# A change to a kernel

A Trainium2 kernel in Tile for eight cores. Each change is traced through the code before it is run; then its result is given, and at the end why.

## The inputs

From the reference program:

~~~python
kernel_name = 'mk_decoder_preln_d1_seqx_r8_2707fd'
~~~

The reference program's inputs, by name, type and shape, before any split over the cores:

~~~text
x: bfloat16 [16, 128, 256]
fside_S2_0: bfloat16 [128]
ctx_2048: bfloat16 [16, 128, 256]
L0_attn_W_Q: bfloat16 [16, 256, 128]
L0_attn_b_Q: bfloat16 [16, 128]
L0_attn_W_K: bfloat16 [16, 256, 128]
L0_attn_b_K: bfloat16 [16, 128]
L0_attn_W_V: bfloat16 [16, 256, 128]
L0_attn_b_V: bfloat16 [16, 128]
L0_attn_W_O: bfloat16 [16, 128, 256]
L0_attn_b_O: bfloat16 [256]
L0_xattn_k: bfloat16 [16, 256]
L0_ffn_gate_w: bfloat16 [16, 256]
L0_ffn_expert_gate_up: bfloat16 [16, 352, 256]
L0_ffn_expert_down: bfloat16 [16, 256, 176]
L0_ffn_shared_gate_up: bfloat16 [1408, 256]
L0_ffn_shared_down: bfloat16 [256, 704]
L0_ffn_shared_gate_vec: bfloat16 [1, 256]
~~~

## The kernel

This version passes the check below.

~~~python
from contextlib import ExitStack
import ml_dtypes
import numpy as np
import concourse.bass as bass
from concourse import mybir
BF = mybir.dt.bfloat16
F32 = mybir.dt.float32
ACT = mybir.ActivationFunctionType
ALU = mybir.AluOpType
AX = mybir.AxisListType
BFN = ml_dtypes.bfloat16
AXES = ("core_a", "core_b", "hbm")
EPS = 1e-5
GROUP = [list(range(8))]
def input_shard_spec():
    return {
        "x": (AXES, None, None),
        "ctx_2048": (AXES, None, None),
        "L0_ffn_expert_gate_up": (AXES, None, None),
        "L0_ffn_shared_gate_up": (AXES, None),
        "L0_ffn_expert_down": (None, AXES, None),
        "L0_ffn_shared_down": (AXES, None),
    }
def _tables():
    f = np.arange(64)
    inv = 1.0 / 10000.0 ** (2 * f / 128.0)
    ang = np.outer(inv, np.arange(128))
    s0 = 128.0 ** -0.25
    cos, sin = np.tile(np.cos(ang) * s0, (2, 2)), np.tile(np.sin(ang) * s0, (2, 2))
    rope = np.concatenate([cos, sin, -sin, cos], 1)
    ident = np.eye(128)
    q = np.arange(128) % 64
    mask_a = np.where(np.arange(64)[None, :] <= q[:, None], 0.0, -1e30)
    mask_b = np.where(np.arange(128)[None, :] <= 64 + q[:, None], 0.0, -1e30)
    bd = np.kron(np.eye(16), np.ones((8, 8)))
    z = np.zeros((128, 184))
    for b in range(2):
        for j in range(8):
            z[b * 64 + j * 8:b * 64 + j * 8 + 8, 56 + b * 64 + j] = 1.0
    const = np.concatenate([ident, mask_a, mask_b, bd, z, rope], 1)
    ex = np.kron(np.eye(16), np.ones((1, 8)))
    return const.astype(BFN), ex.astype(BFN)
def kernel(tc, ins, outs):
    nc = tc.nc
    out = outs[0]
    x, ctxi, fside = ins["x"], ins["ctx_2048"], ins["fside_S2_0"]
    WQ, WK, WV, WO = (ins["L0_attn_W_" + s] for s in "QKVO")
    bQ, bK, bV, bO = (ins["L0_attn_b_" + s] for s in "QKVO")
    kx = ins["L0_xattn_k"]
    gw, egu, edn = ins["L0_ffn_gate_w"], ins["L0_ffn_expert_gate_up"], ins["L0_ffn_expert_down"]
    sgu, sdn, svec = ins["L0_ffn_shared_gate_up"], ins["L0_ffn_shared_down"], ins["L0_ffn_shared_gate_vec"]
    const_np, ex_np = _tables()
    const_d = nc.inline_tensor(const_np, name="const_tab")
    exp_d = nc.inline_tensor(ex_np, name="exp_tab")
    kpad_d = nc.dram_tensor("kpad_d", [16, 384], BF)
    sy, pe, ve, sc, gp = nc.sync, nc.tensor, nc.vector, nc.scalar, nc.gpsimd
    with ExitStack() as es:
        P1 = es.enter_context(tc.tile_pool(name="p1", bufs=1))
        W = es.enter_context(tc.tile_pool(name="work", bufs=2))
        PS = es.enter_context(tc.tile_pool(name="ps", bufs=2, space=bass.MemoryType.PSUM))
        xnat = P1.tile([128, 2, 256], BF, name="xnat")
        sy.dma_start(out=xnat[:], in_=x[:, :, :].rearrange("b q c -> q b c"))
        NC = const_np.shape[1]
        const = P1.tile([128, 632], BF, name="const")
        sc.dma_start(out=const[:], in_=const_d[:, 0:632])
        ident = const[:, 0:128]
        mask_a = const[:, 128:192]
        mask_b = const[:, 192:320]
        bd = const[:, 320:448]
        zsel = const[:, 448:632]
        brow2 = P1.tile([8, 2, 256], BF, name="brow2")
        for i, bsrc in enumerate((bQ, bK)):
            sc.dma_start(out=brow2[:, i, :], in_=bsrc[:, :].rearrange("(a b) d -> a (b d)", b=2))
        kf = P1.tile([16, 256], BF, name="kf")
        sc.dma_start(out=kf[:], in_=kx[:, :])
        ropet = P1.tile([128, 1024], BF, name="ropet")
        sc.dma_start(out=ropet[:], in_=const_d[:, 632:1656])
        rope = ropet[:].rearrange("p (e c t) -> p e c t", e=2, c=2)
        kz = P1.tile([16, 384], BF, name="kz")
        gp.memset(kz[:], 0.0)
        gp.tensor_copy(out=kz[:, 0:256], in_=kf[:, 255::-1])
        gp.dma_start(out=kpad_d[:, :], in_=kz[:])
        wqk = [P1.tile([128, 2, 2, 4, 128], BF, name=f"wqk{g}", tag=f"wqk{g}") for g in range(4)]
        wq, wk = [w[:, 0] for w in wqk], [w[:, 1] for w in wqk]
        wv = [P1.tile([128, 4, 2, 128], BF, name=f"wv{g}") for g in range(4)]
        w1r = P1.tile([88, 8, 256], BF, name="w1r", tag="w1r")
        s1r = P1.tile([88, 2, 256], BF, name="s1r")
        def ldqk(dst, src, g):
            for k in range(2):
                sy.dma_start(out=dst[g][:, k],
                             in_=src[g * 4:(g + 1) * 4].rearrange("n (p k) d -> k p n d", k=2)[k])
        def ldv(g):
            sy.dma_start(out=wv[g][:].rearrange("p n k d -> p n (k d)"),
                         in_=WV[g * 4:(g + 1) * 4].rearrange("n (p k) d -> p n (k d)", k=2))
        for h in range(2):
            for g in (2 * h, 2 * h + 1):
                ldqk(wq, WQ, g)
                ldqk(wk, WK, g)
            if h == 0:
                brow = P1.tile([16, 128], BF, name="brow")
                sy.dma_start(out=brow[:], in_=bV[:, :])
            if h == 1:
                w2sh = P1.tile([32, 3520], BF, name="w2sh", tag="x1r")
                sy.dma_start(out=w2sh[:, 0:2816].rearrange("p (e i) -> p e i", e=16),
                             in_=edn[:, :, :].rearrange("e p i -> p e i"))
                sy.dma_start(out=w2sh[:, 2816:3520], in_=sdn[:, :])
                sy.dma_start(out=w1r[:], in_=egu[:, :, :].rearrange("e r c -> (e r) c").rearrange("(a p) c -> p a c", p=88))
                sy.dma_start(out=s1r[:], in_=sgu[:, :].rearrange("(a p) c -> p a c", p=88))
            ldv(2 * h)
            ldv(2 * h + 1)
        cx = P1.tile([128, 2, 256], BF, name="cx")
        xres = P1.tile([128, 2, 256], BF, name="xres")
        for dst, src in ((cx, ctxi), (xres, x)):
            for b in range(2):
                sy.dma_start(out=dst[b * 64:(b + 1) * 64], in_=src[b].rearrange("(t q) c -> q t c", t=2))
        fs = P1.tile([128, 2], BF, name="fs")
        for b in range(2):
            sy.dma_start(out=fs[b * 64:(b + 1) * 64, :], in_=fside[:].rearrange("(t q) -> q t", t=2))
        wo = P1.tile([128, 16, 256], BF, name="wo")
        for h in range(2):
            sy.dma_start(out=wo[:, h * 8:(h + 1) * 8], in_=WO[h * 8:(h + 1) * 8].rearrange("n d m -> d n m"))
        bo_r = P1.tile([1, 256], BF, name="bo_r")
        sy.dma_start(out=bo_r[:], in_=bO[:].unsqueeze(0))
        tt = P1.tile([128, 16, 256], BF, name="tt")
        kb = kpad_d[:, :]
        x1r = P1.tile([128, 16, 256], BF, name="x1r", tag="x1r")
        for h in range(2):
            sy.dma_start(out=tt[:, h * 8:(h + 1) * 8],
                         in_=bass.AP(tensor=kb.tensor, offset=kb.offset + h * 8 * 384, ap=[[1, 128], [384, 8], [1, 256]]))
        for b in range(2):
            for j in range(8):
                p0 = b * 64 + j * 8
                sy.dma_start(out=x1r[p0:p0 + 8, :, :], in_=ctxi[b].rearrange("(h i) l -> i h l", i=8))
        gr = P1.tile([17, 256], BF, name="gr")
        sy.dma_start(out=gr[0:16, :], in_=gw[:, :])
        sy.dma_start(out=gr[16:17, :], in_=svec[:, :])
        expm = P1.tile([16, 128], BF, name="expm")
        sy.dma_start(out=expm[:], in_=exp_d[:, :])
        ones = P1.tile([1, 256], BF, name="ones")
        ve.memset(ones[:], 1.0)
        mhalf = P1.tile([128, 1], F32, name="mhalf")
        gp.memset(mhalf[:], -0.5)
        def layernorm(src, dst):
            st = W.tile([128, 6], F32, tag="lnst", name="lnst")
            mv = W.tile([128, 2], F32, tag="lnmv", name="lnmv")
            ve.bn_stats(out=st[:], in_=src)
            ve.bn_aggr(out=mv[:], in_=st[:])
            r2 = W.tile([128, 1], F32, tag="lnr2", name="lnr2")
            ve.tensor_scalar(out=mv[:, 1:2], in0=mv[:, 1:2], scalar1=EPS, scalar2=None, op0=ALU.add)
            gp.tensor_tensor(out=r2[:], in0=mv[:, 1:2], in1=mhalf[:], op=ALU.pow)
            ve.tensor_scalar(out=dst, in0=src, scalar1=mv[:, 0:1], scalar2=r2[:, 0:1],
                             op0=ALU.subtract, op1=ALU.mult)
        def mtile(shape, tag="m", dt=F32):
            return PS.tile(shape, dt, tag=tag, name="ps_" + tag, bufs=1 if tag in ("tpa", "tph") else 2)
        bsb = P1.tile([128, 2, 2, 8], F32, name="bsb")
        ptb = mtile([128, 32], "tph", BF)
        for i in range(2):
            for eo in range(2):
                pe.transpose(ptb[:, (i * 2 + eo) * 8:(i * 2 + eo + 1) * 8], brow2[:, i, eo::2], ident[0:8, 0:8])
        ve.tensor_copy(out=bsb[:].rearrange("p a b c -> p (a b c)"), in_=ptb[:])
        xnT = P1.tile([128, 2, 2, 128], BF, name="xnT")
        for b in range(2):
            xn = W.tile([128, 256], BF, tag="xn")
            layernorm(xnat[:, b, :], xn[:])
            pt = mtile([128, 2, 128], "tph", BF)
            for k in range(2):
                pe.transpose(pt[:, k, :], xn[:, k::2], ident)
            ve.tensor_copy(out=xnT[:, :, b, :], in_=pt[:])
        qkr = P1.tile([128, 2, 8, 2, 256], BF, name="qkr")
        qr, kr = qkr[:, 0], qkr[:, 1]
        def proj_qk(pr):
            g, o = pr // 2, (pr % 2) * 2
            for i, wt in enumerate((wq, wk)):
                pq = mtile([128, 2, 256], "acc" if i else "m")
                for eo in range(2):
                    for k in range(2):
                        lw = wt[g][:, k].rearrange("p n d -> p (n d)")[:, o * 128 + eo:(o + 2) * 128:2]
                        pe.matmul(pq[:, eo, :], lhsT=lw, rhs=xnT[:, k].rearrange("p b q -> p (b q)"),
                                  start=(k == 0), stop=(k == 1))
                eo_s = W.tile([128, 2, 256], BF, tag="eo", bufs=3, name="eo")
                for eo in range(2):
                    sc.activation(out=eo_s[:, eo, :], in_=pq[:, eo, :], func=ACT.Identity,
                                  bias=bsb[:, i, eo, pr:pr + 1], scale=1.0)
                ab = W.tile([128, 2, 2, 256], BF, tag="ab", bufs=3, name="ab")
                ve.tensor_tensor(out=ab[:], in0=eo_s[:].unsqueeze(2).to_broadcast([128, 2, 2, 256]), in1=rope,
                                 op=ALU.mult)
                abf = ab[:].rearrange("p e c t -> p e (c t)")
                eng = gp if i == 1 else ve
                eng.tensor_tensor(out=qkr[:, i, pr].rearrange("p c t -> p (c t)"), in0=abf[:, 0], in1=abf[:, 1],
                                  op=ALU.add)
        vs = P1.tile([128, 2, 16, 128], BF, name="vs")
        def proj_v(g):
            for b in range(2):
                pv = mtile([128, 512], "acc" if b else "m")
                for k in range(2):
                    pe.matmul(pv[:], lhsT=xnT[:, k, b, :], rhs=wv[g][:, :, k, :], start=(k == 0), stop=(k == 1))
                (ve.tensor_copy if b else sc.copy)(out=vs[:, b, g * 4:(g + 1) * 4, :], in_=pv[:].rearrange("p (n d) -> p n d", n=4))
        mine_e = P1.tile([128, 4, 352], BF, name="mine_e")
        mine_s = P1.tile([128, 2, 176], BF, name="mine_s")
        w1e = P1.tile([128, 4, 8, 352], BF, name="w1e")
        w1s = P1.tile([128, 2, 1472], BF, name="w1s")
        mine_d = P1.tile([128, 28, 32], BF, name="mine_d")
        w2T = P1.tile([128, 8, 28, 32], BF, name="w2T")
        def shard_w():
            gp.memset(mine_d[64:128, 27, :], 0.0)
            ve.memset(w1s[:, :, 1408:1472], 0.0)
            for k in range(2):
                pt = mtile([128, 880], "tpa", BF)
                for e in range(2):
                    for gu in range(2):
                        for h in range(2):
                            c0 = gu * 352 + e * 176 + h * 88
                            pe.transpose(pt[:, c0:c0 + 88], w1r[:, e * 4 + gu * 2 + h, k * 128:(k + 1) * 128],
                                         ident[0:88, 0:88])
                for h in range(2):
                    pe.transpose(pt[:, 704 + h * 88:792 + h * 88], s1r[:, h, k * 128:(k + 1) * 128],
                                 ident[0:88, 0:88])
                ve.tensor_copy(out=mine_e[:, 2 * k:2 * k + 2, :], in_=pt[:, 0:704].rearrange("p (g f) -> p g f", g=2))
                ve.tensor_copy(out=mine_s[:, k, :], in_=pt[:, 704:880])
            pt = mtile([128, 28, 32], "tpa", BF)
            for j in range(28):
                n = 64 if j == 27 else 128
                src = w2sh[:, j:2816:22] if j < 22 else w2sh[:, 2816 + (j - 22) * 128:2816 + (j - 22) * 128 + n]
                pe.transpose(pt[0:n, j, :], src, ident[0:32, 0:32])
            ve.tensor_copy(out=mine_d[:, 0:27, :], in_=pt[:, 0:27, :])
            ve.tensor_copy(out=mine_d[0:64, 27, :], in_=pt[0:64, 27, :])
            w1s_v = w1s[:, :, 0:1408].rearrange("p k (r f) -> p k r f", r=8)
            with tc.collective(replica_groups=GROUP, shared_outs=[w1e[:], w1s[:], w2T[:]], sems=3) as cc:
                r0, r1, r2 = cc.sems
                i0 = cc.remote_dma_broadcast_einops(w1e[:], mine_e[:], remote_sem=r0, repeat="R p a f -> S p a R f")
                i1 = cc.remote_dma_broadcast_einops(w1s_v, mine_s[:], remote_sem=r1, repeat="R p a f -> S p a R f")
                i2 = cc.remote_dma_broadcast_einops(w2T[:], mine_d[:], remote_sem=r2, repeat="R p a f -> S p R a f")
                cc.wait_inc(r0, i0, acquire=[w1e[:]])
                cc.wait_inc(r1, i1, acquire=[w1s[:]])
                cc.wait_inc(r2, i2, acquire=[w2T[:]])
        zT = P1.tile([128, 2, 16, 128], BF, name="zT")
        def attn_group(t, par, prs):
            nh = len(prs)
            L = 64 * (t + 1)
            ps = mtile([128, nh, L], "s")
            mask = mask_a if t == 0 else mask_b
            pe.matmul(ps[:], lhsT=ident, rhs=mask.unsqueeze(1).to_broadcast([128, nh, L]), start=True, stop=False,
                      skip_group_check=True)
            sl = slice(par * 64, par * 64 + 64)
            for u, pr in enumerate(prs):
                for b in range(2):
                    for c in range(2):
                        q0 = b * 128 + t * 64
                        pe.matmul(ps[b * 64:(b + 1) * 64, u, :], lhsT=qr[sl, pr, c, q0:q0 + 64],
                                  rhs=kr[sl, pr, c, b * 128:b * 128 + L], start=False, stop=(c == 1),
                                  skip_group_check=True)
            nm = W.tile([128, 4], F32, tag="nm", name="nm")
            ve.tensor_reduce(out=nm[:], in_=ps[:], axis=AX.X, op=ALU.max, negate=True)
            p_s = W.tile([128, nh, L], BF, tag="p_s", name="p_s", bufs=2)
            rsum = W.tile([128, 4], F32, tag="rsum", name="rsum")
            for u in range(nh):
                sc.activation(out=p_s[:, u, :], in_=ps[:, u, :], func=ACT.Exp, bias=nm[:, u:u + 1], scale=1.0,
                              accum_out=rsum[:, u:u + 1])
            rinv = W.tile([128, 4], F32, tag="rinv", name="rinv")
            ve.reciprocal(out=rinv[:], in_=rsum[:])
            pn = W.tile([128, nh, L], BF, tag="pn", name="pn")
            gp.tensor_tensor(out=pn[:], in0=p_s[:], in1=rinv[:].unsqueeze(2).to_broadcast([128, nh, L]), op=ALU.mult)
            yield
            ptp = mtile([L, nh, 128], "tpa", BF)
            for u in range(nh):
                pe.transpose(ptp[:, u, :], pn[:, u, :], ident)
            pT = W.tile([128, 4, 128], BF, tag="pT", name="pT")
            ve.tensor_copy(out=pT[0:L], in_=ptp[:])
            pz = mtile([128, 4, 128], "s" if t else "m")
            for u in range(4):
                n = prs[u] * 2 + par
                for b in range(2):
                    bs = slice(b * 64, (b + 1) * 64)
                    pe.matmul(pz[:, u, bs], lhsT=vs[0:L, b, n, :], rhs=pT[0:L, u, bs], start=True, stop=True)
            n0 = prs[0] * 2 + par
            sc.copy(out=zT[:, t, n0:n0 + 7:2, :], in_=pz[:])
            yield
        skx = P1.tile([128, 2, 256], BF, name="skx")
        x2T = P1.tile([128, 2, 2, 128], BF, name="x2T")
        x2e = P1.tile([128, 2, 2, 128, 8], BF, name="x2e")
        def ctx_ops(t):
            if True:
                gp.tensor_scalar(out=skx[:, t, :], in0=cx[:, t, :], scalar1=fs[:, t:t + 1], scalar2=None, op0=ALU.mult)
                pt = mtile([128, 2, 128], "tph", BF)
                for mb in range(2):
                    pe.transpose(pt[:, mb, :], cx[:, t, mb * 128:(mb + 1) * 128], ident)
                for mb in range(2):
                    ve.tensor_copy(out=x2T[:, t, mb, :].rearrange("p (h b j) -> p b h j", h=8, b=2),
                                   in_=pt[:, mb].rearrange("p (b h j) -> p b h j", b=2, h=8))
                    gp.tensor_copy(out=x2e[:, t, mb], in_=x2T[:, t, mb, :].unsqueeze(2).to_broadcast([128, 128, 8]))
        bor = P1.tile([1, 256], BF, name="bor")
        bvT = P1.tile([128, 16], BF, name="bvT")
        def bor_ops():
            ptv = mtile([128, 16], "tph", BF)
            pe.transpose(ptv[:], brow[:], ident[0:16, 0:16])
            ve.tensor_copy(out=bvT[:], in_=ptv[:])
            pb = mtile([1, 256], "acc")
            for n in range(16):
                pe.matmul(pb[:], lhsT=bvT[:, n:n + 1], rhs=wo[:, n, :], start=(n == 0), stop=False)
            pe.matmul(pb[:], lhsT=ones[:, 0:1], rhs=bo_r[:], start=False, stop=True)
            ve.tensor_copy(out=bor[:], in_=pb[:])
        h1 = P1.tile([128, 2, 256], F32, name="h1")
        h2 = P1.tile([128, 2, 256], F32, name="h2")
        x3T = P1.tile([128, 2, 2, 128], BF, name="x3T")
        kv = P1.tile([128, 2, 16, 8, 8], BF, name="kv", tag="w1r")
        wmix = P1.tile([128, 2, 4, 128], BF, name="wmix")
        gT = P1.tile([128, 2, 17], BF, name="gT")
        vecb = P1.tile([128, 2, 128], BF, name="vecb")
        def gate_ops():
            pt = mtile([128, 2, 18], "tph", BF)
            for k in range(2):
                pe.transpose(pt[:, k, 0:17], gr[:, k * 128:(k + 1) * 128], ident[0:17, 0:17])
            ve.tensor_copy(out=gT[:], in_=pt[:, :, 0:17])
            ve.tensor_copy(out=vecb[:], in_=gT[:, :, 16:17].to_broadcast([128, 2, 128]))
        def hyena(t):
            po = mtile([128, 256], "acc")
            for i in range(16):
                n = (i // 8) * 8 + (i % 4) * 2 + (i // 4) % 2
                pe.matmul(po[:], lhsT=zT[:, t, n, :], rhs=wo[:, n, :], start=(i == 0), stop=False)
            pe.matmul(po[:], lhsT=ones[:, 0:128], rhs=bor[:], start=False, stop=True)
            ve.tensor_tensor(out=h1[:, t, :], in0=po[:], in1=xres[:, t, :], op=ALU.add)
            v = W.tile([128, 256], BF, tag="v", name="v")
            layernorm(h1[:, t, :], v[:])
            yield
            pt = mtile([128, 2, 128], "tph", BF)
            for mb in range(2):
                pe.transpose(pt[:, mb, :], v[:, mb * 128:(mb + 1) * 128], ident)
            vT = W.tile([128, 2, 128], BF, tag="vT", name="vT")
            for mb in range(2):
                sc.copy(out=vT[:, mb, :].rearrange("p (h b i) -> p b h i", h=8, b=2),
                        in_=pt[:, mb].rearrange("p (b h i) -> p b h i", b=2, h=8))
                ve.tensor_tensor(
                    out=kv[:, mb], in0=x2e[:, t, mb].rearrange("p (a j) i -> p a j i", j=8),
                    in1=vT[:, mb, :].rearrange("p (a i) -> p a i", i=8).unsqueeze(2).to_broadcast([128, 16, 8, 8]),
                    op=ALU.mult)
            sx = W.tile([128, 256], BF, tag="sx", name="sx")
            gp.tensor_tensor(out=sx[:], in0=v[:], in1=skx[:, t, :], op=ALU.mult)
            pd = mtile([128, 256], "tpa" if t else "m")
            pe.matmul(pd[:], lhsT=bd, rhs=sx[:], start=True, stop=True)
            skc = W.tile([128, 256], BF, tag="skc", name="skc")
            ve.tensor_tensor(out=skc[:], in0=pd[:], in1=cx[:, t, :], op=ALU.mult)
            yield
            pacc = mtile([128, 256], "acc")
            kvv = kv[:].rearrange("p m (h b) j i -> p m h (b j i)", b=2)
            for hh in range(4):
                py = mtile([128, 2, 256], ("acc" if hh % 2 else "tpa") if t else "m")
                for u in range(2):
                    h = hh * 2 + u
                    hg = t * 8 + h
                    pe.matmul(py[:, u, :], lhsT=kvv[:, 0, h, :], rhs=tt[:, hg, 255::-1], start=True, stop=False)
                    pe.matmul(py[:, u, 128:256], lhsT=kvv[:, 1, h, :], rhs=tt[:, hg, 255:127:-1], start=False,
                              stop=True)
                yx = W.tile([128, 2, 256], BF, tag="yx", name="yx")
                ve.tensor_tensor(out=yx[:], in0=py[:], in1=x1r[:, t * 8 + hh * 2:t * 8 + hh * 2 + 2, :], op=ALU.mult)
                for u in range(2):
                    h = hh * 2 + u
                    pe.matmul(pacc[:], lhsT=zsel[:, 56 - 8 * h:184 - 8 * h], rhs=yx[:, u, :], start=(h == 0),
                              stop=False)
                yield
            pe.matmul(pacc[:], lhsT=ident, rhs=skc[:], start=False, stop=True)
            ve.tensor_tensor(out=h2[:, t, :], in0=pacc[:], in1=h1[:, t, :], op=ALU.add)
            x3 = W.tile([128, 256], BF, tag="x3", name="x3")
            layernorm(h2[:, t, :], x3[:])
            pt = mtile([128, 2, 128], "tph", BF)
            for k in range(2):
                pe.transpose(pt[:, k, :], x3[:, k * 128:(k + 1) * 128], ident)
            ve.tensor_copy(out=x3T[:, t], in_=pt[:])
            yield
            pl = mtile([128, 16], "acc")
            for k in range(2):
                pe.matmul(pl[:], lhsT=x3T[:, t, k, :], rhs=gT[:, k, 0:16], start=(k == 0), stop=(k == 1))
            m8 = W.tile([128, 8], F32, tag="m8", name="m8")
            ve.max(out=m8[:], in_=pl[:])
            nh_ = W.tile([128, 1], F32, tag="nh", name="nh")
            ve.tensor_scalar(out=nh_[:], in0=m8[:, 0:1], scalar1=-0.5, scalar2=None, op0=ALU.mult)
            tx = W.tile([128, 16], F32, tag="tx", name="tx")
            sc.activation(out=tx[:], in_=pl[:], func=ACT.Tanh, bias=nh_[:, 0:1], scale=0.5)
            td = W.tile([128, 16], F32, tag="td", name="td")
            ve.tensor_scalar(out=td[:], in0=tx[:], scalar1=-1.0, scalar2=1.0, op0=ALU.mult, op1=ALU.add)
            ex = W.tile([128, 16], F32, tag="ex", name="ex")
            ve.reciprocal(out=td[:], in_=td[:])
            ve.scalar_tensor_tensor(out=ex[:], in0=tx[:], scalar=1.0, in1=td[:], op0=ALU.add, op1=ALU.mult)
            em = W.tile([128, 16], F32, tag="em", name="em")
            es_ = W.tile([128, 1], F32, tag="es", name="es")
            ve.scalar_tensor_tensor(out=em[:], in0=pl[:], scalar=m8[:, 3:4], in1=ex[:], op0=ALU.is_ge, op1=ALU.mult,
                                    accum_out=es_[:])
            cw = W.tile([128, 16], BF, tag="cw", name="cw")
            er = W.tile([128, 1], F32, tag="er", name="er")
            ve.reciprocal(out=er[:], in_=es_[:])
            ve.tensor_scalar(out=cw[:], in0=em[:], scalar1=er[:, 0:1], scalar2=None, op0=ALU.mult)
            ptc = mtile([16, 128], "tph", BF)
            pe.transpose(ptc[:], cw[:], ident)
            cwT = W.tile([16, 128], BF, tag="cwT", name="cwT")
            ve.tensor_copy(out=cwT[:], in_=ptc[:])
            pc = mtile([128, 2, 128], "acc")
            pe.matmul(pc[:, 0, :], lhsT=expm[:], rhs=cwT[:], start=True, stop=True)
            for k in range(2):
                pe.matmul(pc[:, 1, :], lhsT=vecb[:, k, :], rhs=x3T[:, t, k, :], start=(k == 0), stop=(k == 1))
            ve.tensor_copy(out=wmix[:, t, 0:2, :], in_=pc[:, 0:1, :].to_broadcast([128, 2, 128]))
            th = W.tile([128, 128], F32, tag="th", name="th")
            sc.activation(out=th[:], in_=pc[:, 1, :], func=ACT.Tanh, scale=0.5)
            ve.tensor_scalar(out=wmix[:, t, 2:4, :], in0=th[:].unsqueeze(1).to_broadcast([128, 2, 128]),
                             scalar1=0.5, scalar2=0.5, op0=ALU.mult, op1=ALU.add)
            yield
        def ffn(t):
            py2 = mtile([128, 256], "acc")
            yield
            for j0 in range(0, 28, 4):
                pgt = mtile([128, 4, 128], "m")
                put = mtile([128, 4, 128], "s")
                for gu, dstp in enumerate((pgt, put)):
                    for q in range(4):
                        j = j0 + q
                        for k in range(2):
                            if j < 22:
                                lw = w1e[:, 2 * k + gu].rearrange("p r f -> p (r f)")[:, j::22]
                            else:
                                c0 = gu * 704 + (j - 22) * 128
                                lw = w1s[:, k, c0:c0 + 128]
                            pe.matmul(dstp[:, q, :], lhsT=lw, rhs=x3T[:, t, k, :], start=(k == 0), stop=(k == 1))
                sg = W.tile([128, 4, 128], BF, tag="sg", name="sg")
                sc.activation(out=sg[:], in_=pgt[:], func=ACT.Silu)
                s2 = W.tile([128, 4, 128], BF, tag="s2", name="s2", bufs=3)
                ve.tensor_tensor(out=s2[:], in0=put[:], in1=sg[:], op=ALU.mult)
                if j0 < 20:
                    wb = wmix[:, t, 0:1, :].to_broadcast([128, 4, 128])
                elif j0 == 20:
                    wb = wmix[:, t]
                else:
                    wb = wmix[:, t, 2:3, :].to_broadcast([128, 4, 128])
                hT = W.tile([128, 4, 128], BF, tag="hT", name="hT", bufs=4)
                ve.tensor_tensor(out=hT[:], in0=s2[:], in1=wb, op=ALU.mult)
                for q in range(4):
                    j = j0 + q
                    pe.matmul(py2[:], lhsT=hT[:, q, :], rhs=w2T[:, :, j, :], start=(j == 0), stop=(j == 27))
                yield
            mine = P1.tile([128, 256], BF, name=f"mine{t}")
            every = P1.tile([128, 8, 256], BF, name=f"every{t}", tag=f"wqk{2 + t}")
            ve.tensor_tensor(out=mine[:], in0=py2[:], in1=h2[:, t, :], op=ALU.add)
            with tc.collective(replica_groups=GROUP, shared_outs=[every[:]], sems=1) as cc:
                (recv,) = cc.sems
                inc = cc.remote_dma_broadcast_einops(every[:], mine[:], remote_sem=recv, repeat="R p f -> S p R f")
                cc.wait_inc(recv, inc, acquire=[every[:]])
            for b in range(2):
                dst = out[:, t * 64:(t + 1) * 64, :].rearrange("(r b) q f -> b q r f", b=2)[b]
                sy.dma_start(out=dst, in_=every[b * 64:(b + 1) * 64, :, :])
            yield
        def step(g, n=1):
            for _ in range(n):
                next(g, None)
        at = {(t, i): attn_group(t, i % 2, [0, 1, 2, 3] if i < 2 else [4, 5, 6, 7]) for t in range(2) for i in range(4)}
        h0, h1_, f0, f1 = hyena(0), hyena(1), ffn(0), ffn(1)
        for pr in range(4):
            proj_qk(pr)
        proj_qk(4)
        proj_v(0)
        proj_qk(5)
        proj_v(1)
        proj_qk(6)
        step(at[0, 0])
        proj_qk(7)
        step(at[0, 1])
        proj_v(2)
        proj_v(3)
        step(at[0, 2])
        step(at[0, 0])
        step(at[0, 3])
        step(at[0, 1])
        ctx_ops(0)
        shard_w()
        step(at[0, 2])
        step(at[0, 3])
        bor_ops()
        gate_ops()
        step(at[1, 0])
        step(at[1, 1])
        step(h0, 3)
        step(at[1, 0])
        step(at[1, 2])
        step(at[1, 1])
        step(h0, 4)
        step(at[1, 3])
        step(at[1, 2])
        step(h0, 1)
        step(at[1, 3])
        ctx_ops(1)
        step(h0, 9)
        step(h1_, 7)
        step(f0, 4)
        step(h1_, 9)
        step(f0, 9)
        step(f1, 20)
~~~

## The check

Each version is built for the chip and then run in the instruction-level simulator with its race detector on. The run must end, and the outputs must be finite and agree with the reference within bounds. A version can fail by a data race, a semaphore race, a deadlock, NaN or inf, wrong values, a read of memory that it has not written, or a refusal by the build. The simulator fills memory that was never written with NaN and refuses most reads of bytes that still belong to an earlier tile. Tile gives a tile its slot at its first write; tiles of one tag take their slots in the order in which the code first writes them, while other ready work may be reordered; a deadlock over slots is found when the kernel is built.

## Change 1, to the kernel above

~~~diff
--- before.py
+++ after.py
@@ -76,10 +76,6 @@
         ropet = P1.tile([128, 1024], BF, name="ropet")
         sc.dma_start(out=ropet[:], in_=const_d[:, 632:1656])
         rope = ropet[:].rearrange("p (e c t) -> p e c t", e=2, c=2)
-        kz = P1.tile([16, 384], BF, name="kz")
-        gp.memset(kz[:], 0.0)
-        gp.tensor_copy(out=kz[:, 0:256], in_=kf[:, 255::-1])
-        gp.dma_start(out=kpad_d[:, :], in_=kz[:])
         wqk = [P1.tile([128, 2, 2, 4, 128], BF, name=f"wqk{g}", tag=f"wqk{g}") for g in range(4)]
         wq, wk = [w[:, 0] for w in wqk], [w[:, 1] for w in wqk]
         wv = [P1.tile([128, 4, 2, 128], BF, name=f"wv{g}") for g in range(4)]
@@ -92,22 +88,20 @@
         def ldv(g):
             sy.dma_start(out=wv[g][:].rearrange("p n k d -> p n (k d)"),
                          in_=WV[g * 4:(g + 1) * 4].rearrange("n (p k) d -> p n (k d)", k=2))
-        for h in range(2):
-            for g in (2 * h, 2 * h + 1):
-                ldqk(wq, WQ, g)
-                ldqk(wk, WK, g)
-            if h == 0:
-                brow = P1.tile([16, 128], BF, name="brow")
-                sy.dma_start(out=brow[:], in_=bV[:, :])
-            if h == 1:
-                w2sh = P1.tile([32, 3520], BF, name="w2sh", tag="x1r")
-                sy.dma_start(out=w2sh[:, 0:2816].rearrange("p (e i) -> p e i", e=16),
-                             in_=edn[:, :, :].rearrange("e p i -> p e i"))
-                sy.dma_start(out=w2sh[:, 2816:3520], in_=sdn[:, :])
-                sy.dma_start(out=w1r[:], in_=egu[:, :, :].rearrange("e r c -> (e r) c").rearrange("(a p) c -> p a c", p=88))
-                sy.dma_start(out=s1r[:], in_=sgu[:, :].rearrange("(a p) c -> p a c", p=88))
-            ldv(2 * h)
-            ldv(2 * h + 1)
+        for g in range(4):
+            ldqk(wq, WQ, g)
+            ldqk(wk, WK, g)
+        ldv(0)
+        ldv(1)
+        w2sh = P1.tile([32, 3520], BF, name="w2sh", tag="x2e")
+        sy.dma_start(out=w2sh[:, 0:2816].rearrange("p (e i) -> p e i", e=16), in_=edn[:, :, :].rearrange("e p i -> p e i"))
+        sy.dma_start(out=w2sh[:, 2816:3520], in_=sdn[:, :])
+        sy.dma_start(out=w1r[:], in_=egu[:, :, :].rearrange("e r c -> (e r) c").rearrange("(a p) c -> p a c", p=88))
+        sy.dma_start(out=s1r[:], in_=sgu[:, :].rearrange("(a p) c -> p a c", p=88))
+        brow = P1.tile([16, 128], BF, name="brow")
+        sy.dma_start(out=brow[:], in_=bV[:, :])
+        ldv(2)
+        ldv(3)
         cx = P1.tile([128, 2, 256], BF, name="cx")
         xres = P1.tile([128, 2, 256], BF, name="xres")
         for dst, src in ((cx, ctxi), (xres, x)):
@@ -121,21 +115,6 @@
             sy.dma_start(out=wo[:, h * 8:(h + 1) * 8], in_=WO[h * 8:(h + 1) * 8].rearrange("n d m -> d n m"))
         bo_r = P1.tile([1, 256], BF, name="bo_r")
         sy.dma_start(out=bo_r[:], in_=bO[:].unsqueeze(0))
-        tt = P1.tile([128, 16, 256], BF, name="tt")
-        kb = kpad_d[:, :]
-        x1r = P1.tile([128, 16, 256], BF, name="x1r", tag="x1r")
-        for h in range(2):
-            sy.dma_start(out=tt[:, h * 8:(h + 1) * 8],
-                         in_=bass.AP(tensor=kb.tensor, offset=kb.offset + h * 8 * 384, ap=[[1, 128], [384, 8], [1, 256]]))
-        for b in range(2):
-            for j in range(8):
-                p0 = b * 64 + j * 8
-                sy.dma_start(out=x1r[p0:p0 + 8, :, :], in_=ctxi[b].rearrange("(h i) l -> i h l", i=8))
-        gr = P1.tile([17, 256], BF, name="gr")
-        sy.dma_start(out=gr[0:16, :], in_=gw[:, :])
-        sy.dma_start(out=gr[16:17, :], in_=svec[:, :])
-        expm = P1.tile([16, 128], BF, name="expm")
-        sy.dma_start(out=expm[:], in_=exp_d[:, :])
         ones = P1.tile([1, 256], BF, name="ones")
         ve.memset(ones[:], 1.0)
         mhalf = P1.tile([128, 1], F32, name="mhalf")
@@ -159,13 +138,42 @@
                 pe.transpose(ptb[:, (i * 2 + eo) * 8:(i * 2 + eo + 1) * 8], brow2[:, i, eo::2], ident[0:8, 0:8])
         ve.tensor_copy(out=bsb[:].rearrange("p a b c -> p (a b c)"), in_=ptb[:])
         xnT = P1.tile([128, 2, 2, 128], BF, name="xnT")
+        st0 = P1.tile([128, 2, 6], F32, name="st0")
+        mv0 = P1.tile([128, 2, 2], F32, name="mv0")
+        rs0 = P1.tile([128, 2], F32, name="rs0")
         for b in range(2):
-            xn = W.tile([128, 256], BF, tag="xn")
-            layernorm(xnat[:, b, :], xn[:])
-            pt = mtile([128, 2, 128], "tph", BF)
+            ve.bn_stats(out=st0[:, b, :], in_=xnat[:, b, :])
+        for b in range(2):
+            ve.bn_aggr(out=mv0[:, b, :], in_=st0[:, b, :])
+        ve.tensor_scalar(out=rs0[:], in0=mv0[:, :, 1], scalar1=EPS, scalar2=None, op0=ALU.add)
+        gp.tensor_tensor(out=rs0[:], in0=rs0[:], in1=mhalf[:].to_broadcast([128, 2]), op=ALU.pow)
+        for b in range(2):
+            xn = W.tile([128, 256], BF, tag="xn", name="xn")
+            ve.tensor_scalar(out=xn[:], in0=xnat[:, b, :], scalar1=mv0[:, b, 0:1], scalar2=rs0[:, b:b + 1],
+                             op0=ALU.subtract, op1=ALU.mult)
+            pt = mtile([128, 2, 128], "tpa" if b else "tph", BF)
             for k in range(2):
                 pe.transpose(pt[:, k, :], xn[:, k::2], ident)
             ve.tensor_copy(out=xnT[:, :, b, :], in_=pt[:])
+        kz = P1.tile([16, 384], BF, name="kz")
+        gp.memset(kz[:], 0.0)
+        gp.tensor_copy(out=kz[:, 0:256], in_=kf[:, 255::-1])
+        gp.dma_start(out=kpad_d[:, :], in_=kz[:])
+        tt = P1.tile([128, 16, 256], BF, name="tt")
+        kb = kpad_d[:, :]
+        x1r = P1.tile([128, 16, 256], BF, name="x1r")
+        for h in range(2):
+            sy.dma_start(out=tt[:, h * 8:(h + 1) * 8],
+                         in_=bass.AP(tensor=kb.tensor, offset=kb.offset + h * 8 * 384, ap=[[1, 128], [384, 8], [1, 256]]))
+        for b in range(2):
+            for j in range(8):
+                p0 = b * 64 + j * 8
+                sy.dma_start(out=x1r[p0:p0 + 8, :, :], in_=ctxi[b].rearrange("(h i) l -> i h l", i=8))
+        gr = P1.tile([17, 256], BF, name="gr")
+        sy.dma_start(out=gr[0:16, :], in_=gw[:, :])
+        sy.dma_start(out=gr[16:17, :], in_=svec[:, :])
+        expm = P1.tile([16, 128], BF, name="expm")
+        sy.dma_start(out=expm[:], in_=exp_d[:, :])
         qkr = P1.tile([128, 2, 8, 2, 256], BF, name="qkr")
         qr, kr = qkr[:, 0], qkr[:, 1]
         def proj_qk(pr):
@@ -205,7 +213,7 @@
             gp.memset(mine_d[64:128, 27, :], 0.0)
             ve.memset(w1s[:, :, 1408:1472], 0.0)
             for k in range(2):
-                pt = mtile([128, 880], "tpa", BF)
+                pt = mtile([128, 880], "tph", BF)
                 for e in range(2):
                     for gu in range(2):
                         for h in range(2):
@@ -217,7 +225,7 @@
                                  ident[0:88, 0:88])
                 ve.tensor_copy(out=mine_e[:, 2 * k:2 * k + 2, :], in_=pt[:, 0:704].rearrange("p (g f) -> p g f", g=2))
                 ve.tensor_copy(out=mine_s[:, k, :], in_=pt[:, 704:880])
-            pt = mtile([128, 28, 32], "tpa", BF)
+            pt = mtile([128, 28, 32], "tph", BF)
             for j in range(28):
                 n = 64 if j == 27 else 128
                 src = w2sh[:, j:2816:22] if j < 22 else w2sh[:, 2816 + (j - 22) * 128:2816 + (j - 22) * 128 + n]
@@ -277,7 +285,7 @@
             yield
         skx = P1.tile([128, 2, 256], BF, name="skx")
         x2T = P1.tile([128, 2, 2, 128], BF, name="x2T")
-        x2e = P1.tile([128, 2, 2, 128, 8], BF, name="x2e")
+        x2e = P1.tile([128, 2, 2, 128, 8], BF, name="x2e", tag="x2e")
         def ctx_ops(t):
             if True:
                 gp.tensor_scalar(out=skx[:, t, :], in0=cx[:, t, :], scalar1=fs[:, t:t + 1], scalar2=None, op0=ALU.mult)
@@ -366,7 +374,7 @@
                 pe.transpose(pt[:, k, :], x3[:, k * 128:(k + 1) * 128], ident)
             ve.tensor_copy(out=x3T[:, t], in_=pt[:])
             yield
-            pl = mtile([128, 16], "acc")
+            pl = mtile([128, 16], "tpa")
             for k in range(2):
                 pe.matmul(pl[:], lhsT=x3T[:, t, k, :], rhs=gT[:, k, 0:16], start=(k == 0), stop=(k == 1))
             m8 = W.tile([128, 8], F32, tag="m8", name="m8")
@@ -392,7 +400,7 @@
             pe.transpose(ptc[:], cw[:], ident)
             cwT = W.tile([16, 128], BF, tag="cwT", name="cwT")
             ve.tensor_copy(out=cwT[:], in_=ptc[:])
-            pc = mtile([128, 2, 128], "acc")
+            pc = mtile([128, 2, 128], "tpa")
             pe.matmul(pc[:, 0, :], lhsT=expm[:], rhs=cwT[:], start=True, stop=True)
             for k in range(2):
                 pe.matmul(pc[:, 1, :], lhsT=vecb[:, k, :], rhs=x3T[:, t, k, :], start=(k == 0), stop=(k == 1))
@@ -450,30 +458,27 @@
                 next(g, None)
         at = {(t, i): attn_group(t, i % 2, [0, 1, 2, 3] if i < 2 else [4, 5, 6, 7]) for t in range(2) for i in range(4)}
         h0, h1_, f0, f1 = hyena(0), hyena(1), ffn(0), ffn(1)
-        for pr in range(4):
+        for pr in range(7):
             proj_qk(pr)
-        proj_qk(4)
-        proj_v(0)
-        proj_qk(5)
-        proj_v(1)
-        proj_qk(6)
         step(at[0, 0])
         proj_qk(7)
         step(at[0, 1])
-        proj_v(2)
-        proj_v(3)
+        proj_v(0)
+        proj_v(1)
         step(at[0, 2])
         step(at[0, 0])
         step(at[0, 3])
         step(at[0, 1])
-        ctx_ops(0)
+        proj_v(2)
+        proj_v(3)
         shard_w()
         step(at[0, 2])
         step(at[0, 3])
+        ctx_ops(0)
+        step(at[1, 0])
+        step(at[1, 1])
         bor_ops()
         gate_ops()
-        step(at[1, 0])
-        step(at[1, 1])
         step(h0, 3)
         step(at[1, 0])
         step(at[1, 2])
@@ -483,8 +488,8 @@
         step(at[1, 2])
         step(h0, 1)
         step(at[1, 3])
+        step(h0, 9)
         ctx_ops(1)
-        step(h0, 9)
         step(h1_, 7)
         step(f0, 4)
         step(h1_, 9)
~~~

### Trace

1. Hunks in order.
 - The `kz` block (memset, reversed copy, store to `kpad_d`) leaves its early place.
 - Weight loads: all `wqk` first, `ldv(0)`, `ldv(1)`, then `w2sh` under tag "x2e" (was "x1r"), `w1r`, `s1r`, `brow`, `ldv(2)`, `ldv(3)`.
 - `tt`, `x1r`, `gr`, `expm` loads move below `xnT`; `x1r` gets its own tag.
 - First layernorm is batched through new `st0`, `mv0`, `rs0`; the b=1 transpose uses "tpa".
 - `shard_w` transposes move from "tpa" to "tph".
 - `x2e` takes tag "x2e".
 - `pl` and `pc` move from "acc" to "tpa".
 - Schedule: `proj_qk(0..6)` first, `proj_v` later, `ctx_ops(0)` after `shard_w`, `bor_ops`/`gate_ops` after two attention steps, `ctx_ops(1)` after `step(h0, 9)`.

2. `kz` and `kpad_d`. `kf` is loaded near the top by `sc.dma_start(out=kf[:]...)`, and `gp.tensor_copy(out=kz[:, 0:256], in_=kf[:, 255::-1])` still follows it. Does any `tt` load now precede the store? No: `gp.dma_start(out=kpad_d[:, :], in_=kz[:])` is written first, then both `tt` reads of the same DRAM tensor, so the read-after-write is recorded in that direction. Reach: h=0 starts at 0 and ends at 127 + 7*384 + 255 = 3070; h=1 starts at 3072 and ends at 6142, inside 16*384 = 6144. Columns 256 to 383 are zero from the memset.

3. Weight loads. Every tile keeps its whole write: g runs 0..3 for `wq` and `wk`, and `ldv` runs 0,1,2,3. `brow` is written before `bor_ops`, `w1r` and `s1r` before `shard_w`. Only placement in the sync queue changes.

4. Slot "x2e", one buffer. `w2sh` is 3520*2 = 7040 B and `x2e` is 2*2*128*8*2 = 8192 B, so the slot is 8192 B. First writes: `w2sh` by DMA, then `x2e` in `ctx_ops(0)`. Could `x2e` be asked for while `w2sh` still has readers written later? The only reads of `w2sh` are the 28 transposes in `shard_w`. The new schedule has `shard_w()`, two attention steps, then `ctx_ops(0)`. In the old order `ctx_ops(0)` came before `shard_w()`, but there `x2e` had its own slot. The move and the tag change match. The transposes need `ident`, "tph" and the DMA, none of which needs `x2e`, so no cycle forms.

5. `x1r` now owns 8192 B. Its 16 DMAs write partitions p0..p0+8 for p0 = 0, 8, ..., 120: all 128. They no longer wait for `shard_w`; the first reader is `yx` in hyena(0), later in program order.

6. Space. The old pair of slots (x1r shared, x2e alone) and the new pair are both 16384 B. New are `st0` 48 B, `mv0` 16 B, `rs0` 8 B, padded to 64+32+32 = 128 B. The P1 total comes to about 166.8 KB (decimal) and the work pool to about 35.5 KB, near 202,300 B against about 212,800 B. PSUM is 2+2+2+1+1 = 8 banks, unchanged; the `shard_w` tile of 880 bf16 is 1760 B, under 2048 B.

7. Batched layernorm. `bn_stats` writes six values for b=0 and b=1; `bn_aggr` writes `mv0[:, b, 0:2]`. `mv0[:, :, 1]` is [128,2] with step 2, the two variances. EPS is added into `rs0`, then `gp.tensor_tensor(... in1=mhalf[:].to_broadcast([128, 2]), op=ALU.pow)` raises to -0.5. Is the operand legal on GpSimd? All operands are fp32 in SBUF, and a zero step along the free dimension is an ordinary read pattern. `mhalf` is written by `gp.memset` above it. The Trainium skill (GPSIMD Engine Reference) warns that consecutive Pool instructions do not order different cores, but memset, pow and copy here stay on each core's own partitions, and the dependencies are tracked as well. In-place `rs0` keeps identical positions. `scalar1=mv0[:, b, 0:1]` and `scalar2=rs0[:, b:b + 1]` are both fp32 [128,1], so the two pointer scalars share a dtype. The values equal the old mean and rstd, since the old helper also added EPS to the variance.

8. The b=1 transposes go to "tpa": [128,2,128] bf16 is 512 B, copied out by `ve.tensor_copy` in the same pass. The next "tpa" tile is `ptp` of `at[0, 0]`, much later; that tile waits only for this copy.

9. `shard_w` in "tph". Three tiles in sequence, each with readers immediately after it. Neighbours are `pt` of the b=0 layernorm before and `ctx_ops(0)` after; no "tph" tile lives across a yield. In the last one, `pt[0:64, 27, :]` is the only part of column 27 read, and `mine_d[64:128, 27, :]` comes from the memset. No unwritten row is read.

10. `pl`, `pc` in "tpa", one slot. `pl` is last read by the `em` instruction; `pc` first writes after `cwT`, which depends on `em`. Is any "tpa" tile open across this segment? `ptp` is read by its `pT` copy in its own segment; for t=1 `pd` is read by `skc`, and `py` (hh = 0, 2) by `yx` before the yield. All close. `pc` is read by `wmix` and Tanh before the yield; the following `ptp` of `at[1, 3]` waits on that only. The two groups in `pc` open one after the other; the second start clears bits, not data, as the Trainium skill says (PSUM — Partial Sum Buffer), and column 0 is already complete.

11. "acc", two slots: `pacc` of h1 plus odd `py` is 2. After `step(h1_, 7)` it is released; `py2` of f0 holds one slot. Fewer tiles use "acc" now.

12. Attention order. `at[0, 0]` segment one needs pairs 0..3; `proj_qk(0..6)` is done. `at[0, 2]` needs pairs 4..7, and `proj_qk(7)` precedes it. Segment two of `at[0, 0]` reads `vs` heads 0..6 and `at[0, 1]` heads 1..7, written by `proj_v(0)`, `proj_v(1)` just before. Segment two of `at[0, 2]` and `at[0, 3]` reads heads 8..15; `proj_v(2)`, `proj_v(3)` precede.

13. `pn` has two slots, and a third `pn` (for `at[0, 2]`) is written in code before the first is read. Does this lock? Its write waits for the `at[0, 0]` transposes, which need "tpa" and the first `pn` only; neither depends on the third. Next, `at[0, 3]` waits for `at[0, 1]` likewise. The middle trip, `at[1, 2]`, comes after `at[1, 0]` segment two, so the transposes it waits for are written before it.

14. Tail. `ctx_ops(0)` precedes `step(h0, 3)`, which reads `x2e[:, 0]` and `skx[:, 0]`. `bor_ops` precedes the `bor` matmul, and `gate_ops` precedes `gT`. h0 has 8 segments: 3+4+1, so `step(h0, 9)` is empty and `ctx_ops(1)` moves past nothing. It still precedes `step(h1_, 7)`, the first reader of `x2e[:, 1]`. `kv` shares the "w1r" slot and is first written in h0, after `shard_w`.

15. Collectives: `shard_w` keeps its three semaphores and acquires; the destinations have no earlier tenants. The `every` tiles sit on wqk2 and wqk3, whose reads all end by `proj_qk(7)`.

16. The riskiest new access is `x2e` over the bytes of `w2sh`, closed by `shard_w()` standing before `ctx_ops(0)`. Next is single-slot "tpa" for `pl`/`pc`, closed by the `em` → `cw` → `cwT` → `pc` chain. No fault is found; the forecast is a pass.

Verdict before the run: it passes the check (chance of passing: 91 in 100).

### Result

The version passed the check.

## Why change 1 passed

A near version produced NaN or inf:

~~~text
concourse.bass_interp.WorkerFailure: Worker process crashed during simulation: 1 (exit code 1), 2 (exit code 1), 3 (exit code 1), 4 (exit code 1), 5 (exit code 1), 6 (exit code 1), 7 (exit code 1), 8 (exit code 1)
Worker 1 raised bass_rust.NonfiniteError: kpad_d has 262144 nan elements, 100%
(The other workers' errors are in this exception's `raised`, and on stderr.)
~~~

From that version to this one:

~~~diff
--- before.py
+++ after.py
@@ -116,19 +116,4 @@
         bo_r = P1.tile([1, 256], BF, name="bo_r")
         sy.dma_start(out=bo_r[:], in_=bO[:].unsqueeze(0))
-        tt = P1.tile([128, 16, 256], BF, name="tt")
-        kb = kpad_d[:, :]
-        x1r = P1.tile([128, 16, 256], BF, name="x1r")
-        for h in range(2):
-            sy.dma_start(out=tt[:, h * 8:(h + 1) * 8],
-                         in_=bass.AP(tensor=kb.tensor, offset=kb.offset + h * 8 * 384, ap=[[1, 128], [384, 8], [1, 256]]))
-        for b in range(2):
-            for j in range(8):
-                p0 = b * 64 + j * 8
-                sy.dma_start(out=x1r[p0:p0 + 8, :, :], in_=ctxi[b].rearrange("(h i) l -> i h l", i=8))
-        gr = P1.tile([17, 256], BF, name="gr")
-        sy.dma_start(out=gr[0:16, :], in_=gw[:, :])
-        sy.dma_start(out=gr[16:17, :], in_=svec[:, :])
-        expm = P1.tile([16, 128], BF, name="expm")
-        sy.dma_start(out=expm[:], in_=exp_d[:, :])
         ones = P1.tile([1, 256], BF, name="ones")
         ve.memset(ones[:], 1.0)
@@ -175,4 +160,19 @@
         gp.tensor_copy(out=kz[:, 0:256], in_=kf[:, 255::-1])
         gp.dma_start(out=kpad_d[:, :], in_=kz[:])
+        tt = P1.tile([128, 16, 256], BF, name="tt")
+        kb = kpad_d[:, :]
+        x1r = P1.tile([128, 16, 256], BF, name="x1r")
+        for h in range(2):
+            sy.dma_start(out=tt[:, h * 8:(h + 1) * 8],
+                         in_=bass.AP(tensor=kb.tensor, offset=kb.offset + h * 8 * 384, ap=[[1, 128], [384, 8], [1, 256]]))
+        for b in range(2):
+            for j in range(8):
+                p0 = b * 64 + j * 8
+                sy.dma_start(out=x1r[p0:p0 + 8, :, :], in_=ctxi[b].rearrange("(h i) l -> i h l", i=8))
+        gr = P1.tile([17, 256], BF, name="gr")
+        sy.dma_start(out=gr[0:16, :], in_=gw[:, :])
+        sy.dma_start(out=gr[16:17, :], in_=svec[:, :])
+        expm = P1.tile([16, 128], BF, name="expm")
+        sy.dma_start(out=expm[:], in_=exp_d[:, :])
         qkr = P1.tile([128, 2, 8, 2, 256], BF, name="qkr")
         qr, kr = qkr[:, 0], qkr[:, 1]
~~~

The order around `kpad_d` was the easiest thing to break. The change moves the whole `kz` block below `xnT`, so the `tt` loads must move below it too. They do: `gp.dma_start(out=kpad_d[:, :], in_=kz[:])` is written before both loads that use `bass.AP(tensor=kb.tensor, ...)`. Tile records dependencies in the order in which the code writes accesses, so each load waits for the store. This rule comes from the language's dependency tracking and fits the message.

In the near version the `tt` loads stood above the store. A read written first gets no dependency on a later write; the store is held behind the reads instead. The DRAM tensor had never been written, so the simulator gave NaN. The message fits one such load exactly: 128 × 8 × 256 = 262144 elements, 100% of them NaN. It names the tensor but not the instruction; the two `tt` loads are the only reads of `kpad_d` in the code, so the reader is one of them. In the kernel before the change, the early `kz` block gave the same protection.

The move of `x1r`, `gr` and `expm` beside it is harmless: they read kernel inputs or the inline table. The other new sharing also holds: `shard_w()` reads `w2sh` before `ctx_ops(0)` first writes `x2e` in that slot.

On a chip. No chip run of this version is shown, and a pass in the simulator leaves that open.

The trace in hindsight. The forecast was right. Step 2 decided it: it set the `kpad_d` store before both `tt` reads and bounded the reach at 3070 and 6142, inside 6144, which recounts correctly. Step 16 ranked the `x2e` slot as the riskiest access and left `kpad_d` out, although step 2 had closed it. The space total of step 6 recounts to 166,784 + 35,520 = 202,304 B. The pass settles, for the build and the simulator, the doubts about the broadcast operand of `pow`, the "tpa" sharing of `pl` and `pc`, and the third `pn`.

To carry over. When a block that fills a DRAM scratch tensor is moved later in a Tile kernel, check that every load from that tensor is still written after the store. A load written earlier does not wait for it.
